# A change to a kernel

A Trainium2 kernel in raw Bass. Each change is traced through the code before it is run; then its result is given, and at the end why.

## The inputs

From the reference program:

~~~python
kernel_name = 'mk_adaln_d1_jaxref_r8_9aa6c8'
~~~

The reference program's inputs, by name, type and shape:

~~~text
L0_attn_u: float32 [4, 512, 256]
L0_attn_W_in: float32 [4640, 256]
L0_attn_conv_w: float32 [4352, 1, 4]
L0_attn_conv_b: float32 [4352]
L0_attn_z_bias: float32 [256]
L0_attn_D: float32 [32]
L0_attn_W_out: float32 [256, 256]
L0_ffn_W1: float32 [1024, 256]
L0_ffn_W2: float32 [256, 1024]
L0_ffn_W3: float32 [1024, 256]
L0_c: float32 [4, 256]
L0_wmod: float32 [256, 1536]
~~~

## The kernel

This version passes the check below. Parts that the changes do not touch are left out, as marked.

~~~python
from contextlib import ExitStack
import concourse.bass as bass
from concourse import mybir
F32 = mybir.dt.float32
F32R = mybir.dt.float32r
BF16 = mybir.dt.bfloat16
ALU = mybir.AluOpType
ACT = mybir.ActivationFunctionType
P = 128
B, L, D = 4, 512, 256
NH, HD, NS = 32, 8, 64
HID = 1024
TAPS = 4
KT = D // P
CH = L // P
TT = B * CH
JH = 4
NG = NH // JH
GT = 4
GC = JH * HD
NM = HID // P
# ... lines 22 to 31 stand in the diff
        def sem(name):
            return ctx.enter_context(nc.semaphore(name))
        ps = ctx.enter_context(nc.psum_tensor("ps", [P, 8, BANK], F32))
        ht_hi = sb("ht_hi", [P, KT, B * L], F32R)
        ht_lo = sb("ht_lo", [P, KT, B * L], F32R)
        x_tok = sb("x_tok", [P, TT, D], F32)
        cst = sb("cst", [P, 5, P], F32)
        ident, triu, strict, ones, hadamard = (cst[:, i, :] for i in range(5))
# ... lines 40 to 43 left out
        zb_sb = sb("zb_sb", [P, 2], F32)
        gates = sb("gates", [P, B, 2, D], F32)
        shift = sb("shift", [P, 2, KT, B], F32)
        scale1 = sb("scale1", [P, 2, KT, B], F32)
        stats = sb("stats", [P, CH, 6], F32)
        meanvar = sb("meanvar", [P, CH, 2], F32)
# ... lines 50 to 56 stand in the diff
        u_sb = sb("u_sb", [P, TT, D], F32, reg_a)
        xn = sb("xn", [P, 2, CH, D], F32, reg_a)
        wx_raw = sb("wx_raw", [P, 2, KT, P], F32, reg_a)
        wx_hi = sb("wx_hi", [P, 2, KT, P], F32R, reg_a)
        wx_lo = sb("wx_lo", [P, 2, KT, P], F32R, reg_a)
        h32 = sb("h32", [P, KT, L], F32, reg_a)
# ... lines 63 to 65 left out
        w2_hi = sb("w2_hi", [P, NM, D], F32R)
        w2_lo = sb("w2_lo", [P, NM, D], F32R)
        reg_b = ExitStack()
        c_sb = sb("c_sb", [P, KT, B], F32, reg_b)
        c_exp = sb("c_exp", [P, KT, B], F32, reg_b)
        c_silu = sb("c_silu", [P, KT, B], F32, reg_b)
# ... lines 72 to 80 stand in the diff
        wg_hi = sb("wg_hi", [P, GT, KT, P], F32R, reg_b)
        wg_lo = sb("wg_lo", [P, GT, KT, P], F32R, reg_b)
        cw_act = sb("cw_act", [P, GT, 2], F32, reg_b)
        cw_dve = sb("cw_dve", [P, GT, 3], F32, reg_b)
        p_slot = sb("p_slot", [P, TT, JH], F32, reg_b)
        acc = sb("acc", [P, 2, GT, L], F32, reg_b)
        decay = sb("decay", [P, JH, L], F32, reg_b)
        reg_c = ExitStack()
# ... lines 89 to 95 stand in the diff
        sp_a = sb("sp_a", [P, B, CH, NH], F32, reg_c)
        reg_c.close()
        mix = sb("mix", [P, JH, L], F32, reg_b)
        b_tok = sb("b_tok", [P, 2, 3 * P], F32, reg_b)
        yt_sb = sb("yt_sb", [2 * GC, L], F32, reg_b)
        xds = sb("xds", [P, 2, NV, GC], F32, reg_b)
        st_sb = sb("st_sb", [P, 2, 3, GC], F32, reg_b)
        xs = sb("xs", [P, 2, JH * (P + HD)], F32, reg_b)
        y_off = sb("y_off", [P, 3, GC], F32, reg_b)
        reg_b.close()
        hid_hi = sb("hid_hi", [P, NM, L], F32R)
        yv = sb("yv", [P, CH, D], F32)
        u2 = sb("u2", [P, CH, D], F32)
        sz = sb("sz", [P, KT, L], F32)
        gy = sb("gy", [P, KT, L], F32)
        hid_lo = sb("hid_lo", [P, NM, L], F32R)
        hid = sb("hid", [P, 2, L], F32)
        silu_sb = sb("silu_sb", [P, 2, L], F32)
        xn2 = sb("xn2", [P, CH, D], F32)
        h32b = sb("h32b", [P, KT, L], F32)
        h2_hi = sb("h2_hi", [P, KT, L], F32R)
        h2_lo = sb("h2_lo", [P, KT, L], F32R)
# ... lines 118 to 130 stand in the diff
        up_mm silu_done hid_done hhi2 hlo2 down_mm out_mul x2_done
        """.split()
        s = {n: sem(n) for n in names}
        block = ctx.enter_context(nc.Block())
        @block.sync
        def _(sp):
            def load(dst, src, name):
                sp.dma_start(dst, src).then_inc(s[name], 16)
            u_b = u.rearrange("(b c p) d -> b p c d", b=B, p=P)
            out_b = out.rearrange("(b c p) d -> b p c d", b=B, p=P)
            load(c_sb[:], c_t, "ld_c")
            load(u_sb[:, 0:CH, :], u_b[0], "ld_u0")
            load(cst[:], consts, "ld_cst")
            load(wmod_sb[:, :, 0:2 * D], wmod[:, :, 0:2 * D], "ld_wmod")
            load(wx_raw[:], w_x, "ld_wx")
            load(wa_raw[:], w_a, "ld_wa")
            load(conv_sb[:], conv, "ld_conv")
            for b in range(1, B):
# ... lines 149 to 165 stand in the diff
                if b:
                    sp.wait_ge(s["x1_done"], 2 * b)
                load(u2[:], u_b[b], "ld_res")
            for b in range(B):
                sp.wait_ge(s["x2_done"], SLOTS + CH * (b + 1))
                sp.dma_start(out_b[b], x_tok[:, b * CH:(b + 1) * CH, :]).then_inc(s["st_out"], 16)
            sp.wait_ge(s["st_out"], 16 * B)
        @block.tensor
        def _(pe):
            mm = nc.tensor.matmul
            def split_mm(o, w_hi, w_lo, x_hi, x_lo, first, last):
                mm(o, w_hi, x_hi, start=first, stop=False)
                mm(o, w_hi, x_lo, start=False, stop=False)
                return mm(o, w_lo, x_hi, start=False, stop=last)
            def modulation(kinds, bank):
                pe.wait_ge(s["c_silu_done"], 1)
                for k, kind in enumerate(kinds):
                    for m in range(KT):
                        o = ps[:, bank, (2 * k + m) * B:(2 * k + m + 1) * B]
                        for kt in range(KT):
                            i = mm(o, wmod_sb[:, kt, kind * D + m * P:kind * D + (m + 1) * P], c_silu[:, kt, :],
                                   start=(kt == 0), stop=(kt == KT - 1))
                i.then_inc(s["mod_mm"], 1)
            def norm_transposes(b):
# ... lines 190 to 192 left out
                for c in range(CH):
                    for kt in range(KT):
                        i = nc.tensor.transpose(ps[:, 2 + kt, c * P:(c + 1) * P],
                                                xn[:, b % 2, c, kt * P:(kt + 1) * P], ident)
                i.then_inc(s["lnT_mm"], 1)
            def gate_rows(b):
                if b < 2:
                    pe.wait_ge(s["h32_done"], KT * B)
                else:
                    pe.wait_ge(s["gate_ev"], b - 1)
# ... lines 203 to 206 left out
                i.then_inc(s["gate_mm"], 1)
# ... lines 208 to 237 left out
            pe.wait_ge(s["ld_cst"], 16)
            norm_transposes(0)
            pe.wait_ge(s["ld_wmod"], 16)
            modulation((0, 1), 0)
            pe.wait_ge(s["mod_ev"], 2)
# ... lines 243 to 251 left out
            pe.wait_ge(s["ld_wmod2"], 16)
            modulation((3, 4), 7)
            pe.wait_ge(s["c_rows_done"], KT * B)
# ... lines 255 to 258 left out
            pe.wait_ge(s["mod_ev"], 4)
            mm(ps[:, 7, :], triu, sp_a[:].rearrange("p b c h -> p (b c h)"), start=True,
               stop=True).then_inc(s["ptok_mm"], 1)
            pe.wait_ge(s["xtok_ev"], 2 * B)
            for c in range(CH - 1):
                for t in range(CH - 1 - c):
                    v = V0[c] + t
                    o = ps[:, 4 + v // 3, (v % 3) * B * NH:(v % 3 + 1) * B * NH]
                    i = mm(o, strict, sp_a[:, :, c, :], start=True, stop=(t == 0))
                    for k in range(t):
                        i = mm(o, ones, sp_a[:, :, c + 1 + k, :], start=False, stop=(k == t - 1))
# ... lines 270 to 283 stand in the diff
            def b_transposes(q, b, p, first):
                pe.wait_ge(s["taps"], 12 * q + 3 * (p + 1))
                if not first or p:
                    pe.wait_ge(s["bt_ev"], 2 * q + p)
                for c in range(CH - 1):
# ... lines 289 to 299 stand in the diff
                    pe.wait_ge(s["mixed"], 4 * q + 2 * p)
                for c in range(CH):
                    for a in range(2):
                        i = mm(ps[:, 2 + a, c * P:(c + 1) * P],
                               acc[NS * a:NS * (a + 1), b % 2, p, c * P:(c + 1) * P],
                               acc[NS * a:NS * (a + 1), b % 2, 2 + p, c * P:(c + 1) * P],
                               start=True, stop=True)
                        if c == CH - 1:
                            i.then_inc(s["score"], 1)
            def states(q, b):
                pe.wait_ge(s["bt_ev"], 2 * q + 2)
                pe.wait_ge(s["xds_done"], 3 * q + 3)
                for p in range(2):
                    for c in range(CH - 1):
                        n = CH - 1 - c
                        o = ps[:, 6, 3 * P + p * 48 + c * 16:3 * P + (p + 1) * 48]
                        i = mm(o, b_tok[:, p, c * P:(c + 1) * P],
                               xds[:, b % 2, V0[c]:V0[c] + n, 16 * p:16 * (p + 1)],
                               start=(c == 0), stop=(c == CH - 2))
                i.then_inc(s["state"], 1)
            def inter(q, b, first):
                pe.wait_ge(s["st_copy"], 2 * q + 2)
# ... lines 322 to 324 left out
                for c in range(1, CH):
                    for p in range(2):
                        i = mm(ps[GC:2 * GC, 7, c * P:(c + 1) * P], st_sb[:, p, c - 1, :],
                               acc[:, b % 2, 2 + p, c * P:(c + 1) * P], start=(p == 0), stop=(p == 1))
                i.then_inc(s["inter"], 1)
            def intra(q, b):
                pe.wait_ge(s["xs_done"], q + 1)
                pe.wait_ge(s["mixed"], 4 * q + 4)
# ... lines 333 to 338 left out
            def y_transposes(q):
                pe.wait_ge(s["yt_ev"], 2 * q + 2)
                pe.sem_inc(s["pe_waits"], 1)
# ... lines 342 to 346 left out
            def w2_transform(n):
                if n < 2:
                    pe.wait_ge(s["taps"], NG * B * GT * 3)
                else:
                    pe.wait_ge(s["mixed"], NG * B * JH)
                mm(ps[:, n, :], hadamard, stage[:, NM * D + n * BANK:NM * D + (n + 1) * BANK], start=True,
                   stop=True).then_inc(s["w2_mm"], 1)
            def z_project(b, zt):
                if not isinstance(b, int):
# ... lines 356 to 360 left out
                for kt in range(KT):
                    x0 = ht_hi[:, kt, bass.ds(b * L, L)]
                    x1 = ht_lo[:, kt, bass.ds(b * L, L)]
                    i = split_mm(ps[:, zt, :], wz_hi[:, zt, kt, :], wz_lo[:, zt, kt, :], x0, x1, kt == 0, kt == KT - 1)
                i.then_inc(s["z_mm"], 1)
            def step(g, b, gq=None, gr=None):
                bq, br = (b - 1) % B, (b - 2) % B
                q = gq * B + bq if gq is not None else None
                r = gr * B + br if gr is not None else None
                first = r is None
                project = g is not None
                if not project:
                    pe.wait_ge(s["bfly"], 6)
# ... lines 374 to 381 stand in the diff
                    w2_transform(0)
# ... lines 383 to 390 stand in the diff
                    proj(g, b, 1)
                else:
                    w2_transform(1)
                if r is not None:
                    y_transposes(r)
                if q is not None:
                    scores(q, bq, 1, first)
                if project:
                    proj(g, b, 2)
                else:
                    z_project(0, 0)
                if q is not None:
                    states(q, bq)
                if project:
                    proj(g, b, 3)
                else:
# ... lines 407 to 433 stand in the diff
                for b in range(B):
                    step(g, b, gq=(g - 1 if b == 0 else g), gr=(g - 1 if b < 2 else g))
            step(None, 0, gq=NG - 1, gr=NG - 1)
            intra(NG * B - 1, B - 1)
            def yT_transposes(b, bank):
                if isinstance(b, int):
                    src = x_tok[:, b * CH:(b + 1) * CH, :]
                    pe.wait_ge(s["y_done"], (NG - 1) * B + b + 1)
# ... lines 442 to 445 left out
                for kt in range(KT):
                    for c in range(CH):
                        i = nc.tensor.transpose(ps[:, bank + kt, c * P:(c + 1) * P], src[:, c, kt * P:(kt + 1) * P], ident)
                    i.then_inc(s["yT_mm"], 1)
            def out_project(b, bank):
                pe.wait_ge(s["gated"], KT * (b + 1))
                for c in range(CH):
                    for kt in range(KT):
                        i = mm(ps[:, bank + c // 2, (c % 2) * D:(c % 2 + 1) * D], gy[:, kt, c * P:(c + 1) * P],
# ... lines 455 to 457 left out
            def norm2_transposes(b):
                pe.wait_ge(s["xn2_done"], CH * (b + 1))
                for kt in range(KT):
                    for c in range(CH):
                        i = nc.tensor.transpose(ps[:, 6 + kt, c * P:(c + 1) * P], xn2[:, c, kt * P:(kt + 1) * P], ident)
                    i.then_inc(s["lnT2"], 1)
            def up(b, fronts):
# ... lines 465 to 467 left out
                for m in range(NM):
                    if m >= 2:
                        pe.wait_ge(s["hid_done"], b * NM + m - 1)
                    for half in range(2):
                        for kt in range(KT):
                            i = split_mm(ps[:, 2 * half + m % 2, :], w13_hi[:, m, half, kt, :],
# ... lines 474 to 476 left out
            def down(b, c):
# ... lines 478 to 480 left out
                for m in range(NM):
                    i = split_mm(ps[:, 4 + c % 2, 0:D], hid_hi[:, m, c * P:(c + 1) * P], hid_lo[:, m, c * P:(c + 1) * P],
                                 w2_hi[:, m, :], w2_lo[:, m, :], m == 0, m == NM - 1)
                i.then_inc(s["down_mm"], 1)
            def ffn_step(b, normed, ahead):
# ... lines 486 to 491 left out
                down(b, 0)
                if ahead:
                    yT_transposes(b + 2, 2)
                down(b, 1)
                if ahead:
# ... lines 497 to 503 stand in the diff
            y_transposes(NG * B - 1)
            pe.wait_ge(s["ld_wo"], 16)
            out_project(0, 4)
            z_project(1, 0)
            z_project(1, 1)
            pe.wait_ge(s["w2_split"], 4)
            yT_transposes(1, 2)
            pe.wait_ge(s["y_done"], NG * B)
            norm2_transposes(0)
            out_project(1, 2)
            with pe.Fori(0, B - 2) as b:
# ... lines 515 to 518 left out
        def _(act):
            af = nc.scalar.activation
            act.wait_ge(s["ld_c"], 16)
            af(c_exp[:], c_sb[:], ACT.Exp, scale=-1.0).then_inc(s["c_exp_done"], 1)
            def h_parts(b):
                act.wait_ge(s["lnT_mm"], b + 1)
                for kt in range(KT):
# ... lines 526 to 528 left out
                    af(h32[:, kt, :], ps[:, 2 + kt, :], ACT.Identity, bias=shift[:, 0, kt, b:b + 1],
                       scale=scale1[:, 0, kt, b:b + 1]).then_inc(s["h32_done"], 1)
                for kt in range(KT):
                    act.wait_ge(s["h32_done"], KT * b + kt + 1)
                    nc.scalar.copy(ht_hi[:, kt, b * L:(b + 1) * L], h32[:, kt, :]).then_inc(s["hhi_done"], 1)
# ... lines 534 to 540 left out
            def x_evacuate(b):
                for xt in range(2):
                    n = 2 * b + xt
                    act.wait_ge(s["xT_mm"], n + 1)
                    nc.scalar.copy(x_tok[:, b * CH:(b + 1) * CH, xt * P:(xt + 1) * P],
                                   ps[:, 4 + xt, :].rearrange("p (c m) -> p c m", c=CH)).then_inc(s["xtok_ev"], 1)
            act.wait_ge(s["mod_ev"], 2)
            act.wait_ge(s["ld_conv"], 16)
# ... lines 549 to 555 left out
            def gate_size(b):
                act.wait_ge(s["gate_mm"], b + 1)
                af(gates[:, b].rearrange("p k d -> p (k d)"), ps[:, 2 + b % 2, :], ACT.Abs).then_inc(s["gate_abs"], 1)
            act.wait_ge(s["a_mm"], 1)
            af(a_abs[:], ps[:, 6, :], ACT.Abs).then_inc(s["abs_done"], 1)
            act.wait_ge(s["abs_done"], 1)
            af(a_exp[:], a_abs[:], ACT.Exp, scale=-1.0).then_inc(s["aexp_done"], 1)
            act.wait_ge(s["aexp_done"], 1)
            af(a_exp[:], a_exp[:], ACT.Ln, bias=1.0).then_inc(s["aln_done"], 1)
            x_evacuate(B - 1)
            act.wait_ge(s["p_copy"], 1)
            af(e_tok[:].rearrange("p t h -> p (t h)"), ps[:, 7, :], ACT.Exp, scale=-1.0).then_inc(s["e_done"], 1)
            act.wait_ge(s["dk_mm"], 1)
            for k in range(2):
# ... lines 570 to 595 stand in the diff
                af(decay[:, j, :], decay[:, j, :], ACT.Exp, scale=-1.0).then_inc(s["exp_done"], 1)
            def inter_evacuate(r, start):
                act.wait_ge(s["inter"], r + 1)
                if not start:
                    act.wait_ge(s["y_tok"], r)
                nc.scalar.copy(yt_sb[GC:2 * GC, P:], ps[GC:2 * GC, 7, P:]).then_inc(s["yt_ev"], 1)
            def intra_evacuate(r):
                act.wait_ge(s["intra"], r + 1)
                nc.scalar.copy(yt_sb[0:GC, :], ps[0:GC, 7, :]).then_inc(s["yt_ev"], 1)
            def w2_upper(n):
                act.wait_ge(s["w2_mm"], n + 1)
                nc.scalar.copy(w2_hi[:, 2 * n:2 * n + 2, :].rearrange("p m d -> p (m d)"),
                               ps[:, n, :]).then_inc(s["w2_hi_done"], 1)
            def step(g, b, attend=True, project=True, gq=None, gr=None, first=False):
                bq = (b - 1) % B
                q = gq * B + bq if attend else None
                first_r = isinstance(gr, int) and gr == 0 and b == 2
                if project and b == 0:
                    if attend:
                        act.wait_ge(s["tap0"], g * (GT * B))
                    nc.scalar.copy(cw_act[:], conv_sb[:, bass.ds(g * GT, GT), TAPS - 1:TAPS + 1]).then_inc(s["cwa"], 1)
                if project and b == 1:
                    act.wait_ge(s["exp_done"], g * 4 * B) if not (isinstance(g, int) and g == 0) else None
                    nc.scalar.mul(p_slot[:], p_tok[:, :, bass.ds(g * JH, JH)], -1.0).then_inc(s["p_sl"], 1)
                    act.wait_ge(s["p_sl"], g + 1)
                if attend:
                    b_evacuate(q, 0)
                    decays(q, bq, 0, first)
                if gr is not None:
                    inter_evacuate(gr * B + (b - 2) % B, first_r)
                if project:
                    if b == 0:
                        act.wait_ge(s["cwa"], g + 1)
# ... lines 629 to 631 left out
                if attend:
                    decays(q, bq, 1, first)
                if gr is not None:
                    intra_evacuate(gr * B + (b - 2) % B)
                if attend:
                    decays(q, bq, 2, first)
# ... lines 638 to 642 left out
                if attend:
                    decays(q, bq, 3, first)
# ... lines 645 to 647 left out
            act.wait_ge(s["xT_mm"], 2 * B)
            nc.scalar.copy(cw_act[:], conv_sb[:, 0:GT, TAPS - 1:TAPS + 1]).then_inc(s["cwa"], 1)
            act.wait_ge(s["cwa"], 1)
            last_tap(0, 0, 0)
            last_tap(0, 0, 1)
            gate_size(2)
# ... lines 654 to 659 stand in the diff
                for b in range(B):
                    step(g, b, gq=(g - 1 if b == 0 else g), gr=(g - 1 if b < 2 else g))
            step(None, 0, gq=NG - 1, gr=NG - 1, project=False)
            def silu_gate(b):
                for zt in range(2):
                    act.wait_ge(s["z_mm"], 2 * b + zt + 1)
                    if not (isinstance(b, int) and b == 0):
                        act.wait_ge(s["gated"], KT * (b - 1) + zt + 1)
                    af(sz[:, zt, :], ps[:, zt, :], ACT.Silu, bias=zb_sb[:, zt:zt + 1]).then_inc(s["silu_z"], 1)
            def h2_parts(b):
                for kt in range(KT):
                    act.wait_ge(s["lnT2"], KT * b + kt + 1)
                    af(h32b[:, kt, :], ps[:, 6 + kt, :], ACT.Identity, bias=shift[:, 1, kt, bass.ds(b, 1)],
                       scale=scale1[:, 1, kt, bass.ds(b, 1)]).then_inc(s["h32b_done"], 1)
                for kt in range(KT):
                    act.wait_ge(s["h32b_done"], KT * b + kt + 1)
                    nc.scalar.copy(h2_hi[:, kt, :], h32b[:, kt, :]).then_inc(s["h2hi_done"], 1)
            def hidden(b):
                for m in range(NM):
                    n = b * NM + m
                    act.wait_ge(s["up_mm"], n + 1)
                    af(silu_sb[:, m % 2, :], ps[:, m % 2, :], ACT.Silu).then_inc(s["silu_done"], 1)
                    act.wait_ge(s["hid_done"], n + 1)
                    nc.scalar.copy(hid_hi[:, m, :], hid[:, m % 2, :]).then_inc(s["hhi2"], 1)
            act.wait_ge(s["ld_zb"], 16)
            inter_evacuate(NG * B - 1, False)
            silu_gate(0)
            intra_evacuate(NG * B - 1)
# ... lines 688 to 699 left out
        def _(dve):
            ts = nc.vector.tensor_scalar
            tt = nc.vector.tensor_tensor
            stt = nc.vector.scalar_tensor_tensor
            dve.wait_ge(s["c_exp_done"], 1)
            ts(c_exp[:], c_exp[:], 1.0, None, ALU.add).then_inc(s["c_one"], 1)
            dve.wait_ge(s["c_one"], 1)
            nc.vector.reciprocal(c_exp[:], c_exp[:]).then_inc(s["c_rec"], 1)
            dve.wait_ge(s["c_rec"], 1)
            tt(c_silu[:], c_sb[:], c_exp[:], ALU.mult).then_inc(s["c_silu_done"], 1)
            dve.wait_ge(s["c_silu_done"], 1)
            def normalise(src, dst, n, names):
# ... lines 712 to 714 left out
                for c in range(CH):
                    dve.wait_ge(s[st], n * CH + c + 1)
                    dve.sem_inc(s["dve_waits"], 1)
# ... lines 718 to 729 left out
            def taps(a, bank, w, name, n, between=()):
                for k in range(TAPS - 1):
                    d = k + 1
                    if k:
                        dve.wait_ge(s[name], n + k)
                    stt(a[:, d:], ps[:, bank, 0:L - d], w[:, TAPS - 1 - d:TAPS - d], a[:, d:], ALU.mult,
                        ALU.add).then_inc(s[name], 1)
                    if k < len(between):
                        between[k]()
# ... lines 739 to 743 left out
            def modulation(n):
                dve.wait_ge(s["mod_mm"], n + 1)
                mod = ps[:, 7 * n, 0:2 * KT * B].rearrange("p (k m b) -> p k m b", k=2, m=KT)
                nc.vector.tensor_copy(shift[:, n], mod[:, 0]).then_inc(s["mod_ev"], 1)
                ts(scale1[:, n], mod[:, 1], 1.0, None, ALU.add).then_inc(s["mod_ev"], 1)
            def gate_rows(b):
                gp = ps[:, 2 + b % 2, :]
                gt = gates[:, b].rearrange("p k d -> p (k d)")
                sign = xn[:, b % 2, 0:2, :].rearrange("p c d -> p (c d)")
                dve.wait_ge(s["gate_abs"], b + 1)
                if b < 2:
                    dve.wait_ge(s["lnT_mm"], B)
                else:
                    dve.wait_ge(s["gate_ev"], b - 1)
                ts(sign, gp, 0.0, 2.0, ALU.is_ge, ALU.mult).then_inc(s["gate_sign"], 1)
                ts(gt, gt, 0.25, None, ALU.max).then_inc(s["gate_sign"], 1)
                dve.wait_ge(s["gate_sign"], 2 * b + 2)
                stt(gt, sign, -1.0, gt, ALU.add, ALU.mult).then_inc(s["gate_ev"], 1)
            norm1(0)
            dve.wait_ge(s["ld_wx"], 16)
            nc.vector.tensor_copy(wx_hi[:], wx_raw[:]).then_inc(s["wx_split"], 1)
            dve.wait_ge(s["wx_split"], 1)
            tt(wx_lo[:], wx_raw[:], wx_hi[:].bitcast(F32), ALU.subtract).then_inc(s["wx_split"], 1)
            modulation(0)
            dve.wait_ge(s["ld_wa"], 16)
            nc.vector.tensor_copy(wa_hi[:], wa_raw[:]).then_inc(s["wa_split"], 1)
            dve.wait_ge(s["wa_split"], 1)
            tt(wa_lo[:], wa_raw[:], wa_hi[:].bitcast(F32), ALU.subtract).then_inc(s["wa_split"], 1)
            norm1(1)
            for kt in range(KT):
                for b in range(B):
                    nc.vector.tensor_copy(c_rows[:, kt, b, :],
# ... lines 776 to 782 stand in the diff
                dve.wait_ge(s["ld_conv"], 16)
                x_taps(b)
            dve.wait_ge(s["aln_done"], 1)
            stt(sp_a[:].rearrange("p b c h -> p (b c h)"), ps[:, 6, :], 0.0, a_exp[:], ALU.max,
                ALU.add).then_inc(s["sp_done"], 1)
# ... lines 788 to 802 stand in the diff
                dve.wait_ge(s["score"], 4 * q + j + 1)
                dve.wait_ge(s["masked"], 4 * q + j + 1)
                if not first:
                    dve.wait_ge(s["intra"], q)
                tt(mix[:, j, :], ps[:, 2 + j % 2, :], decay[:, j, :], ALU.mult).then_inc(s["mixed"], 1)
# ... lines 808 to 814 stand in the diff
                    src = ps[NS * a:NS * (a + 1), 6, 3 * P:3 * P + 96].rearrange("n (p t w) -> n p t w", p=2, t=3)
                    for p in range(2):
                        k = 2 * HD * p + HD * a
                        i = nc.vector.tensor_copy(st_sb[NS * a:NS * (a + 1), p, :, k:k + HD],
                                                  src[:, p, :, HD * a:HD * (a + 1)])
                    i.then_inc(s["st_copy"], 1)
            def y_combine(gq, q, b):
                x = x_tok[:, b * CH:(b + 1) * CH, bass.ds(gq * GC, GC)]
                x_later = x_tok[:, b * CH + 1:(b + 1) * CH, bass.ds(gq * GC, GC)]
                y = ps[:, 7, 0:2 * P].rearrange("p (c k w) -> p c k w", c=CH, k=2)
                def from_earlier():
                    dve.wait_ge(s["y_tok"], q + 1)
                    e = e_tok[:, b * CH + 1:(b + 1) * CH, bass.ds(gq * JH, JH)]
                    tt(y_off[:].rearrange("p c (j e) -> p c j e", j=JH),
                       y[:, 1:, 1].rearrange("p c (j e) -> p c j e", j=JH),
                       e.unsqueeze(3).to_broadcast([P, 3, JH, HD]), ALU.mult).then_inc(s["yoff_done"], 1)
                def inside():
                    dve.wait_ge(s["xd_done"], q + 1)
                    tt(x, y[:, :, 0], x, ALU.add).then_inc(s["y_mid"], 1)
                def total():
                    dve.wait_ge(s["yoff_done"], q + 1)
                    dve.wait_ge(s["y_mid"], q + 1)
                    tt(x_later, x_later, y_off[:], ALU.add).then_inc(s["y_done"], 1)
                return from_earlier, inside, total
            def w2_lower(n):
# ... lines 840 to 842 left out
                tt(w, ps[:, n, :], h.bitcast(F32), ALU.subtract).then_inc(s["w2_split"], 1)
            def step(g, b, attend=True, project=True, gq=None, gr=None, first=False):
                bq = (b - 1) % B
                q = gq * B + bq if attend else None
                if project and b == 0:
                    if attend:
                        dve.wait_ge(s["taps"], g * (3 * GT * B))
                    nc.vector.tensor_copy(cw_dve[:], conv_sb[:, bass.ds(g * GT, GT), 0:3]).then_inc(s["cwd"], 1)
                if project:
                    if b == 0:
                        dve.wait_ge(s["cwd"], g + 1)
# ... lines 854 to 872 left out
            nc.vector.tensor_copy(cw_dve[:], conv_sb[:, 0:GT, 0:3]).then_inc(s["cwd"], 1)
            dve.wait_ge(s["cwd"], 1)
# ... lines 875 to 886 left out
            def gate(b):
                for kt in range(KT):
# ... lines 889 to 893 left out
                    tt(gy[:, kt, :], ps[:, bank + kt, :], sz[:, kt, :], ALU.mult).then_inc(s["gated"], 1)
            def residual1(b):
# ... lines 896 to 898 left out
                for h in range(2):
# ... lines 900 to 904 left out
                    tt(ga_out[:, h], o, ga, ALU.mult).then_inc(s["res_mul"], 1)
# ... lines 906 to 910 left out
            def norm2(b):
                dve.wait_ge(s["ld_c"], 16)
# ... lines 913 to 916 left out
            def h2_low(b):
                for kt in range(KT):
                    dve.wait_ge(s["h2hi_done"], KT * b + kt + 1)
                    tt(h2_lo[:, kt, :], h32b[:, kt, :], h2_hi[:, kt, :].bitcast(F32),
                       ALU.subtract).then_inc(s["h2lo_done"], 1)
            def hidden(b):
                for m in range(NM):
# ... lines 924 to 926 left out
                    tt(hid[:, m % 2, :], ps[:, 2 + m % 2, :], silu_sb[:, m % 2, :], ALU.mult).then_inc(s["hid_done"], 1)
# ... lines 928 to 930 left out
            def hidden_low(n, m):
                dve.wait_ge(s["hhi2"], n + 1)
                tt(hid_lo[:, m, :], hid[:, m % 2, :], hid_hi[:, m, :].bitcast(F32), ALU.subtract).then_inc(s["hlo2"], 1)
            def residual2(b, c):
# ... lines 935 to 939 left out
                tt(t, ps[:, 4 + c % 2, 0:D].unsqueeze(1), gates[:, bass.ds(b, 1), 1, :], ALU.mult).then_inc(s["out_mul"], 1)
                dve.wait_ge(s["out_mul"], SLOTS + n + 1)
                tt(x, x, t, ALU.add).then_inc(s["x2_done"], 1)
# ... lines 943 to 968 left out
            with dve.Fori(0, B - 2) as b:
# ... lines 970 to 973 left out
        def _(pool):
            gp = nc.gpsimd
            def await_unit(name, value):
                pool.wait_ge(s[name], value)
                pool.sem_inc(s["pool_waits"], 1)
            gp.memset(minus_half[:], -0.5).then_inc(s["half_set"], 1)
            pool.wait_ge(s["half_set"], 1)
            def split_tile(g, t):
                n = (g * GT + t) * 2
                gp.tensor_copy(wg_hi[:, t], wg_raw[:, t]).then_inc(s["w_split"], 1)
                await_unit("w_split", n + 1)
                gp.tensor_tensor(wg_lo[:, t], wg_raw[:, t], wg_hi[:, t].bitcast(F32), ALU.subtract).then_inc(s["w_split"], 1)
            def inverse_root(n, eps_name, name):
                await_unit(eps_name, n + 1)
                gp.tensor_tensor(rstd[:], vareps[:], minus_half[:], ALU.pow).then_inc(s[name], 1)
            def h_low(b):
                for kt in range(KT):
                    pool.wait_ge(s["hhi_done"], KT * b + kt + 1)
                    gp.tensor_tensor(ht_lo[:, kt, b * L:(b + 1) * L], h32[:, kt, :],
                                     ht_hi[:, kt, b * L:(b + 1) * L].bitcast(F32), ALU.subtract).then_inc(s["hlo_done"], 1)
            inverse_root(0, "eps1", "rs")
            for b in range(B):
                if b + 1 < B:
                    inverse_root(b + 1, "eps1", "rs")
                h_low(b)
# ... lines 999 to 1006 stand in the diff
            gp.tensor_tensor(wz_lo[:], wz_raw[:], wz_hi[:].bitcast(F32), ALU.subtract).then_inc(s["wz_split"], 1)
            pool.wait_ge(s["ld_d"], 16)
            def scale_x(gq, q, b, first, second):
                if not first:
                    await_unit("state", q)
                for c in range(CH - 1):
                    n = CH - 1 - c
                    xc = x_tok[:, b * CH + c:b * CH + c + 1, bass.ds(gq * GC, GC)]
                    x4 = xc.rearrange("p t (j e) -> p t j e", j=JH).to_broadcast([P, n, JH, HD])
                    d4 = dec[:, V0[c]:V0[c] + n, b, bass.ds(gq * JH, JH)].unsqueeze(3).to_broadcast([P, n, JH, HD])
                    o4 = xds[:, b % 2, V0[c]:V0[c] + n, :].rearrange("p t (j e) -> p t j e", j=JH)
                    gp.tensor_tensor(o4, x4, d4, ALU.mult).then_inc(s["xds_done"], 1)
                if not (first or second):
                    await_unit("intra", q - 1)
                x = x_tok[:, b * CH:(b + 1) * CH, bass.ds(gq * GC, GC)]
                own = xs[:, b % 2].rearrange("p (j n) -> p j n", j=JH)[:, :, 0:P]
                own = own.rearrange("p j (c w) -> p c j w", c=CH)[:, :, :, 0:HD]
                gp.tensor_copy(own, x.rearrange("p c (j e) -> p c j e", j=JH)).then_inc(s["xs_done"], 1)
                await_unit("xs_done", q + 1)
                await_unit("xds_done", 3 * q + 3)
                x4 = x.rearrange("p c (j e) -> p c j e", j=JH)
                d4 = d_sb[:, bass.ds(gq * JH, JH)].unsqueeze(1).unsqueeze(3).to_broadcast([P, CH, JH, HD])
                gp.tensor_tensor(x4, x4, d4, ALU.mult).then_inc(s["xd_done"], 1)
            def mask(q, j):
                await_unit("exp_done", 4 * q + j + 1)
                v = decay[:, j, :].rearrange("p (c l) -> p c l", c=CH)
                gp.affine_select(out=v, in_=v, compare_op=ALU.is_ge, fill=0.0, base=0, pattern=[[0, CH], [1, P]],
                                 channel_multiplier=-1).then_inc(s["masked"], 1)
            def step(g, b, gq, first=False, split=False):
                bq = (b - 1) % B
# ... lines 1037 to 1040 left out
                if split:
                    await_unit("ld_wg", (g + 2) * 16)
                    for t in range(2):
                        await_unit("proj", (g * B + B - 1) * GT + t + 1)
# ... lines 1045 to 1047 left out
                if split:
                    for t in range(2, 4):
                        await_unit("proj", (g * B + B - 1) * GT + t + 1)
                        split_tile(g + 1, t)
            pool.wait_ge(s["dec_done"], 1)
# ... lines 1053 to 1055 left out
            for b in range(1, B):
                step(0, b, 0, first=(b == 1), split=(b == B - 1))
                if b == 1:
# ... lines 1059 to 1061 left out
                    pool.wait_ge(s["gate_ev"], B)
                for m in range(3 * (b - 1), min(3 * b, NM)):
                    gp.tensor_copy(w13_hi[:, m], w13r[:, m]).then_inc(s["w13_hi_done"], 1)
                    pool.wait_ge(s["w13_hi_done"], m + 1)
                    gp.tensor_tensor(w13_lo[:, m], w13r[:, m], w13_hi[:, m].bitcast(F32),
                                     ALU.subtract).then_inc(s["w13_split"], 1)
# ... lines 1068 to 1071 left out
            def butterfly(k):
# ... lines 1073 to 1077 left out
                gp.tensor_tensor(dst[:, :, 0], src[:, :, 0], src[:, :, 1], ALU.add).then_inc(s["bfly"], 1)
                gp.tensor_tensor(dst[:, :, 1], src[:, :, 0], src[:, :, 1], ALU.subtract).then_inc(s["bfly"], 1)
# ... lines 1080 to 1086 left out
            def y_values(b):
                gp.tensor_copy(yv[:], x_tok[:, bass.ds(b * CH, CH), :]).then_inc(s["yv_done"], 1)
# ... lines 1089 to 1094 left out
def _layout(i):
# ... lines 1096 to 1099 left out
    nb = NH * NS
# ... lines 1101 to 1103 left out
    bt = tiles(w_in[D:D + nb]).reshape(P, NG, 2, KT, P)
    ct = tiles(w_in[D + nb:D + 2 * nb]).reshape(P, NG, 2, KT, P)
    taps = np.concatenate([conv_w, f["L0_attn_conv_b"][:, None]], axis=1)
    xc = taps[:D].reshape(2, P, TAPS + 1)
    bc = taps[D:D + nb].reshape(NG, 2, P, TAPS + 1)
    cc = taps[D + nb:].reshape(NG, 2, P, TAPS + 1)
    groups = np.concatenate([bc, cc], axis=1).reshape(NG * GT, P, TAPS + 1)
    w1, w3 = (tiles(f[n]) for n in ("L0_ffn_W1", "L0_ffn_W3"))
    n = np.arange(P)
    had = np.array([[1.0]])
    while len(had) < P:
        had = np.block([[had, had], [had, -had]])
    consts = np.stack([np.eye(P), n[:, None] <= n[None, :], n[:, None] > n[None, :], np.ones((P, P)),
                       had / np.sqrt(HID)], axis=1).astype(np.float32)
    return {
        "u": f["L0_attn_u"].reshape(B * L, D),
        "w_bc": np.concatenate([bt, ct], axis=2).transpose(1, 0, 2, 3, 4),
# ... lines 1121 to 1123 left out
        "conv": np.concatenate([groups, xc], axis=0).transpose(1, 0, 2),
        "d_rows": np.broadcast_to(f["L0_attn_D"], (P, NH)),
        "z_bias": f["L0_attn_z_bias"].reshape(2, P).T,
        "w_out": k_major(f["L0_attn_W_out"]),
        "w13": np.stack([w1, w3], axis=2).reshape(P, -1),
        "w2": f["L0_ffn_W2"].T.reshape(NM, P, D).transpose(1, 0, 2).reshape(P, -1),
# ... lines 1130 to 1136 stand in the diff
    import concourse.bacc as _bacc
    from concourse import mybir as _mybir
    from concourse.bass_utils import run_bass_kernel_spmd as _run
    nc = _bacc.Bacc("TRN2", target_bir_lowering=False, num_devices=1)
    arrays, args = {}, []
    for name, a in _layout(inputs).items():
        a = _np.ascontiguousarray(a)
# ... lines 1144 to 1149 stand in the diff
~~~

## The check

Each version is built for the chip and then run in the instruction-level simulator with its race detector on. The run must end, and the outputs must be finite and agree with the reference within bounds. A version can fail by a data race, a semaphore race, a deadlock, NaN or inf, wrong values, a read of memory that it has not written, or a refusal by the build. The simulator fills memory that was never written with NaN and refuses most reads of bytes that still belong to an earlier tile.

## Change 1, to the kernel above

~~~diff
--- before.py
+++ after.py
@@ -22,10 +22,11 @@
 BANK = 512
 EPS = 1e-5
 SLOTS = 2
+PROJ_BANK = [0, 1, 4, 5]
 V0 = [0, 3, 5]
 NV = 6
 def adaln_ssm_ffn_kernel(nc, u, w_bc, w_x, w_a, w_z, conv, d_rows, z_bias, w_out, w13, w2, c_t, wmod,
-                         consts, head_hot, out):
+                         consts, out, sums_d):
     with ExitStack() as ctx:
         def sb(name, shape, dt, where=ctx):
             return where.enter_context(nc.sbuf_tensor(name, shape, dt))
@@ -50,7 +51,6 @@
         vareps = sb("vareps", [P, CH], F32)
         rstd = sb("rstd", [P, CH], F32)
         minus_half = sb("minus_half", [P, CH], F32)
-        ident_bf = sb("ident_bf", [P, P], BF16)
         stage = sb("stage", [P, 2 * NM * D], F32)
         reg_a = ExitStack()
         wmod_sb = sb("wmod_sb", [P, KT, 6 * D], F32, reg_a)
@@ -72,9 +72,7 @@
         p_tok = sb("p_tok", [P, TT, NH], F32, reg_b)
         e_tok = sb("e_tok", [P, TT, NH], F32, reg_b)
         dec = sb("dec", [P, NV, B, NH], F32, reg_b)
-        pT = sb("pT", [3 * NH, TT * P], BF16, reg_b)
-        sel = sb("sel", [3 * NH, NH, P], BF16, reg_b)
-        hot_sb = sb("hot_sb", [3 * NH, NH], F32, reg_b)
+        sums = sb("sums", [P, JH, L], F32, reg_b)
         conv_sb = sb("conv_sb", [P, NG * GT + 2, TAPS + 1], F32, reg_b)
         d_sb = sb("d_sb", [P, NH], F32, reg_b)
         wg_raw = sb("wg_raw", [P, GT, KT, P], F32, reg_b)
@@ -89,7 +87,7 @@
         c_rows = sb("c_rows", [P, KT, B, P], F32, reg_c)
         a_abs = sb("a_abs", [P, TT * NH], F32, reg_c)
         a_exp = sb("a_exp", [P, TT * NH], F32, reg_c)
-        parts = sb("parts", [P, TT, 3, NH], BF16, reg_c)
+        sums_t = sb("sums_t", [P, L], F32, reg_c)
         wa_raw = sb("wa_raw", [P, KT, NH], F32, reg_c)
         wa_hi = sb("wa_hi", [P, KT, NH], F32R, reg_c)
         wa_lo = sb("wa_lo", [P, KT, NH], F32R, reg_c)
@@ -118,13 +116,13 @@
         ga_out = stage[:, 0:4 * D].rearrange("p (n c d) -> p n c d", n=2, c=2)
         gb_out = stage[:, 4 * D:6 * D].rearrange("p (n c d) -> p n c d", n=2, c=1)
         names = """
-        ld_c ld_wmod ld_wmod2 ld_u0 ld_u1 ld_u2 ld_u3 ld_cst ld_wx ld_wa ld_conv ld_hot sel_done ld_d ld_wg ld_wz ld_zb ld_wo
+        ld_c ld_wmod ld_wmod2 ld_u0 ld_u1 ld_u2 ld_u3 ld_cst ld_wx ld_wa ld_conv ld_sum0 ld_sum1 ld_sum2 ld_sum3 st_sums ld_d ld_wg ld_wz ld_zb ld_wo
         ld_w13 ld_w2 ld_res st_out
-        c_exp_done c_one c_rec c_silu_done c_rows_done mod_mm mod_ev gate_mm gate_abs gate_sign gate_ev ident_done
+        c_exp_done c_one c_rec c_silu_done c_rows_done mod_mm mod_ev gate_mm gate_abs gate_sign gate_ev
         bnst bnag eps1 rs half_set xn_done lnT_mm h32_done hhi_done hlo_done wx_split wa_split wz_split
         xp_mm xtap xtaps xT_mm xtok_ev a_mm abs_done aexp_done aln_done sp_done ptok_mm dk_mm
-        e_done dec_done p_copy part_step parts_done pT_mm pT_ev st_zero
-        wraw_free w_split cwa cwd p_sl pool_waits dve_waits pe_waits proj tap0 taps bt bt_ev csb diff_done exp_done score mixed state st_copy masked
+        e_done dec_done p_copy sumsT_mm sumsT_ev st_zero
+        wraw_free w_split cwa cwd p_sl pool_waits dve_waits pe_waits proj tap0 taps bt bt_ev diff_done exp_done score mixed state st_copy masked
         xds_done xs_done xd_done inter intra yt_ev y_tok xs_zero yoff_done y_mid y_done
         w13_hi_done w13_split bfly w2_mm w2_hi_done w2_split
         yv_done z_mm yT_mm silu_z gated oproj res_mul x1_done bn2 ag2 eps2 rs2 xn2_done lnT2 h32b_done h2hi_done h2lo_done
@@ -149,17 +147,39 @@
                 load(u_sb[:, b * CH:(b + 1) * CH, :], u_b[b], f"ld_u{b}")
             load(wg_raw[:], w_bc[0], "ld_wg")
             load(wmod_sb[:, :, 2 * D:], wmod[:, :, 2 * D:], "ld_wmod2")
-            load(hot_sb[:], head_hot, "ld_hot")
             load(d_sb[:], d_rows, "ld_d")
             load(wz_raw[:], w_z, "ld_wz")
             load(zb_sb[:], z_bias, "ld_zb")
             load(wo_sb[:], w_out, "ld_wo")
             load(stage[:], w13, "ld_w13")
-            with sp.Fori(1, NG) as g:
+            sp.wait_ge(s["sumsT_ev"], 1)
+            for c in range(CH):
+                sp.dma_start(sums_d.rearrange("(b h) (c l) -> c h b l", b=B, c=CH)[c],
+                             sums_t[c * NH:(c + 1) * NH, :].rearrange("h (b l) -> h b l", b=B)).then_inc(s["st_sums"], 16)
+            sp.wait_ge(s["st_sums"], 16 * CH)
+            def load_sums(g, b, first=False):
+                q = g * B + b
+                for j in range(JH):
+                    if not first:
+                        sp.wait_ge(s["diff_done"], 4 * q + j - 3)
+                    row = sums_d[bass.ds(b * NH + g * JH + j, 1), :]
+                    sp.dma_start(sums[:, j, :], row.to_broadcast([P, L])).then_inc(s[f"ld_sum{j}"], 16)
+            def load_group(g):
                 sp.wait_ge(s["w_split"], g * (2 * GT))
                 sp.dma_start(wg_raw[:], w_bc[bass.ds(g, 1)].rearrange("a p t k m -> p (a t) k m")).then_inc(s["ld_wg"], 16)
+            load_sums(0, 0, first=True)
+            load_group(1)
+            for b in range(1, B):
+                load_sums(0, b)
             sp.wait_ge(s["w13_split"], NM)
             load(stage[:, 0:NM * D], w2, "ld_w2")
+            with sp.Fori(1, NG - 1) as g:
+                for b in range(B):
+                    load_sums(g, b)
+                    if b == 1:
+                        load_group(g + 1)
+            for b in range(B):
+                load_sums(NG - 1, b)
             sp.wait_ge(s["xd_done"], NG * B)
             sp.wait_ge(s["proj"], NG * B * GT)
             for b in range(B):
@@ -270,14 +290,12 @@
             i.then_inc(s["dk_mm"], 1)
             def proj(g, b, t):
                 n = (g * B + b) * GT + t
-                if isinstance(g, int) and g == 0 and b == 0 and t < 2:
-                    pass
-                else:
-                    pe.wait_ge(s["taps"], (n - 1) * 3)
+                if not (isinstance(g, int) and g == 0 and b == 0):
+                    pe.wait_ge(s["taps"], (n - GT + 1) * 3)
                 if b == 0:
                     pe.wait_ge(s["w_split"], (g * GT + t) * 2 + 2)
                 for kt in range(KT):
-                    i = split_mm(ps[:, t % 2, :], wg_hi[:, t, kt, :], wg_lo[:, t, kt, :],
+                    i = split_mm(ps[:, PROJ_BANK[t], :], wg_hi[:, t, kt, :], wg_lo[:, t, kt, :],
                                  ht_hi[:, kt, b * L:(b + 1) * L], ht_lo[:, kt, b * L:(b + 1) * L],
                                  kt == 0, kt == KT - 1)
                 i.then_inc(s["proj"], 1)
@@ -289,11 +307,6 @@
                     i = nc.tensor.transpose(ps[:, 6, c * P:(c + 1) * P],
                                             acc[:, b % 2, p, c * P:(c + 1) * P], ident)
                 i.then_inc(s["bt"], 1)
-            def running_sums(g, q, b, j, first):
-                if not first or j >= 2:
-                    pe.wait_ge(s["diff_done"], 4 * q + j - 1)
-                mm(ps[:, 4 + j % 2, :], sel[:, bass.ds(g * JH + j, 1), :].rearrange("p a m -> p (a m)"),
-                   pT[:, b * L:(b + 1) * L], start=True, stop=True).then_inc(s["csb"], 1)
             def scores(q, b, p, first):
                 pe.wait_ge(s["taps"], 12 * q + 3 * (3 + p))
                 if not first or p:
@@ -374,8 +387,6 @@
                     pe.wait_ge(s["wz_split"], 2)
                 if q is not None:
                     b_transposes(q, bq, 0, first)
-                    running_sums(gq, q, bq, 0, first)
-                    running_sums(gq, q, bq, 1, first)
                 if project:
                     proj(g, b, 0)
                 else:
@@ -383,8 +394,6 @@
                 if r is not None:
                     intra(r, br)
                 if q is not None:
-                    running_sums(gq, q, bq, 2, first)
-                    running_sums(gq, q, bq, 3, first)
                     scores(q, bq, 0, first)
                     b_transposes(q, bq, 1, first)
                 if project:
@@ -407,27 +416,26 @@
                     z_project(0, 1)
                 if q is not None:
                     inter(q, bq, first)
+            pe.wait_ge(s["p_copy"], 1)
+            for b in range(B):
+                i = nc.tensor.transpose(ps[:, 6, b * P:(b + 1) * P],
+                                        p_tok[:, b * CH:(b + 1) * CH, :].rearrange("p c h -> p (c h)"), ident)
+            i.then_inc(s["sumsT_mm"], 1)
             pe.wait_ge(s["xtaps"], 3 * 2 * B)
             proj(0, 0, 0)
             proj(0, 0, 1)
-            pe.wait_ge(s["parts_done"], 1)
-            pe.wait_ge(s["e_done"], 1)
-            part_ps = ps[:, 6:8, :].rearrange("p k n -> p (k n)").bitcast(BF16)
-            for t in range(TT):
-                i = nc.tensor.transpose(part_ps[0:3 * NH, t * P:(t + 1) * P],
-                                        parts[:, t, :, :].rearrange("p k h -> p (k h)"), ident_bf[:])
-            i.then_inc(s["pT_mm"], 1)
             gate_rows(2)
             gate_rows(3)
+            pe.wait_ge(s["dec_done"], 1)
             proj(0, 0, 2)
             proj(0, 0, 3)
-            pe.wait_ge(s["pT_ev"], 2)
+            pe.wait_ge(s["sumsT_ev"], 1)
+            pe.wait_ge(s["e_done"], 1)
             pe.wait_ge(s["gate_ev"], B)
             pe.wait_ge(s["dec_done"], 1)
             pe.wait_ge(s["p_copy"], 1)
             pe.wait_ge(s["st_zero"], 1)
             pe.wait_ge(s["xs_zero"], 1)
-            pe.wait_ge(s["sel_done"], 1)
             for b in range(1, B):
                 step(0, b, gq=0, gr=(None if b == 1 else 0))
             with pe.Fori(1, NG) as g:
@@ -497,7 +505,7 @@
                     out_project(b + 2, 2)
                 down(b, 2)
                 down(b, 3)
-            pe.wait_ge(s["diff_done"], NG * B * JH)
+            pe.wait_ge(s["taps"], NG * B * GT * 3)
             yT_transposes(0, 4)
             w2_transform(2)
             w2_transform(3)
@@ -570,26 +578,24 @@
                 i = af(dec[:, 3 * k:3 * k + 3, :, :].rearrange("p v b h -> p (v b h)"), ps[:, 4 + k, 0:3 * B * NH],
                        ACT.Exp, scale=-1.0)
             i.then_inc(s["dec_done"], 1)
+            act.wait_ge(s["sumsT_mm"], 1)
+            nc.scalar.copy(sums_t[:], ps[:, 6, :]).then_inc(s["sumsT_ev"], 1)
             gate_size(0)
             gate_size(1)
-            act.wait_ge(s["pT_mm"], 1)
-            for k in range(2):
-                nc.scalar.copy(pT[:, k * 1024:(k + 1) * 1024],
-                               ps[0:3 * NH, 6 + k, :].bitcast(BF16)).then_inc(s["pT_ev"], 1)
             def last_tap(g, b, t):
                 n = (g * B + b) * GT + t
                 act.wait_ge(s["proj"], n + 1)
-                af(acc[:, b % 2, t, :], ps[:, t % 2, :], ACT.Identity, bias=cw_act[:, t, 1:2],
+                af(acc[:, b % 2, t, :], ps[:, PROJ_BANK[t], :], ACT.Identity, bias=cw_act[:, t, 1:2],
                    scale=cw_act[:, t, 0:1]).then_inc(s["tap0"], 1)
             def b_evacuate(q, p):
                 act.wait_ge(s["bt"], 2 * q + p + 1)
                 nc.scalar.copy(b_tok[:, p, :], ps[:, 6, 0:3 * P]).then_inc(s["bt_ev"], 1)
             def decays(q, b, j, first):
-                act.wait_ge(s["csb"], 4 * q + j + 1)
+                act.wait_ge(s[f"ld_sum{j}"], 16 * (q + 1))
                 if not first:
                     act.wait_ge(s["mixed"], 4 * q + j - 3)
                 for c in range(CH):
-                    i = af(decay[:, j, c * P:(c + 1) * P], ps[:, 4 + j % 2, c * P:(c + 1) * P], ACT.Relu,
+                    i = af(decay[:, j, c * P:(c + 1) * P], sums[:, j, c * P:(c + 1) * P], ACT.Relu,
                            bias=p_slot[:, b * CH + c, j:j + 1])
                 i.then_inc(s["diff_done"], 1)
                 act.wait_ge(s["diff_done"], 4 * q + j + 1)
@@ -654,6 +660,7 @@
             gate_size(3)
             last_tap(0, 0, 2)
             last_tap(0, 0, 3)
+            act.wait_ge(s["st_sums"], 16 * CH)
             for b in range(1, B):
                 step(0, b, gq=0, gr=(None if b == 1 else 0), first=(b == 1))
             with act.Fori(1, NG) as g:
@@ -776,7 +783,6 @@
                                           c_silu[:, kt, b:b + 1].to_broadcast([P, P])).then_inc(s["c_rows_done"], 1)
             nc.vector.memset(st_sb[:], 0.0).then_inc(s["st_zero"], 1)
             nc.vector.memset(xs[:], 0.0).then_inc(s["xs_zero"], 1)
-            nc.vector.tensor_copy(ident_bf[:], ident).then_inc(s["ident_done"], 1)
             for b in range(B):
                 if b + 2 < B:
                     norm1(b + 2)
@@ -788,15 +794,6 @@
             modulation(1)
             dve.wait_ge(s["ptok_mm"], 1)
             nc.vector.tensor_copy(p_tok[:].rearrange("p t h -> p (t h)"), ps[:, 7, :]).then_inc(s["p_copy"], 1)
-            dve.wait_ge(s["p_copy"], 1)
-            rest = a_abs[:].rearrange("p (t h) -> p t h", h=NH)
-            nc.vector.tensor_copy(parts[:, :, 0, :], p_tok[:]).then_inc(s["part_step"], 1)
-            dve.wait_ge(s["part_step"], 1)
-            tt(rest, p_tok[:], parts[:, :, 0, :], ALU.subtract).then_inc(s["part_step"], 1)
-            dve.wait_ge(s["part_step"], 2)
-            nc.vector.tensor_copy(parts[:, :, 1, :], rest).then_inc(s["part_step"], 1)
-            dve.wait_ge(s["part_step"], 3)
-            tt(parts[:, :, 2, :], rest, parts[:, :, 1, :], ALU.subtract).then_inc(s["parts_done"], 1)
             gate_rows(0)
             gate_rows(1)
             def mix_head(q, j, first):
@@ -808,7 +805,7 @@
             def conv_tile(g, b, t, between=()):
                 n = (g * B + b) * GT + t
                 dve.wait_ge(s["tap0"], n + 1)
-                taps(acc[:, b % 2, t, :], t % 2, cw_dve[:, t, :], "taps", 3 * n, between)
+                taps(acc[:, b % 2, t, :], PROJ_BANK[t], cw_dve[:, t, :], "taps", 3 * n, between)
             def copy_states(q, first):
                 dve.wait_ge(s["state"], q + 1)
                 for a in range(2):
@@ -999,8 +996,6 @@
             pool.wait_ge(s["ld_wg"], 16)
             for t in range(GT):
                 split_tile(0, t)
-            pool.wait_ge(s["ld_hot"], 16)
-            gp.tensor_copy(sel[:], hot_sb[:].unsqueeze(2).to_broadcast([3 * NH, NH, P])).then_inc(s["sel_done"], 1)
             pool.wait_ge(s["ld_wz"], 16)
             gp.tensor_copy(wz_hi[:], wz_raw[:]).then_inc(s["wz_split"], 1)
             pool.wait_ge(s["wz_split"], 1)
@@ -1130,7 +1125,6 @@
         "c_t": f["L0_c"].T.reshape(KT, P, B).transpose(1, 0, 2),
         "wmod": f["L0_wmod"].reshape(KT, P, 6 * D).transpose(1, 0, 2),
         "consts": consts,
-        "head_hot": np.tile(np.eye(NH, dtype=np.float32), (3, 1)),
     }
 def kernel(**inputs):
     import numpy as _np
@@ -1144,6 +1138,7 @@
         arrays[f"in_{name}"] = a
         args.append(nc.dram_tensor(f"in_{name}", a.shape, _mybir.dt.from_np(a.dtype), kind="ExternalInput").ap())
     args.append(nc.dram_tensor("out_0", (B * L, D), _mybir.dt.float32, kind="ExternalOutput").ap())
+    args.append(nc.dram_tensor("running_sums", (B * NH, L), _mybir.dt.float32).ap())
     adaln_ssm_ffn_kernel(nc, *args)
     r = _run(nc, [arrays], core_ids=[0])
     return r.results[0]["out_0"].reshape(B, L, D)
~~~

### Trace

1. The hunks in order.
- Constants and signature: `PROJ_BANK = [0, 1, 4, 5]`; `head_hot` goes, `sums_d` (DRAM) comes last.
- `ident_bf`, `pT`, `sel`, `hot_sb` go; `sums` [P,4,512] F32 enters reg_b. In reg_c `parts` is replaced by `sums_t` [P,512] F32.
- Semaphores: eight removed (`ld_hot`, `sel_done`, `csb`, `pT_mm` and others), seven added (`ld_sum0..3`, `st_sums`, `sumsT_mm`, `sumsT_ev`).
- SP: stores `sums_t` to `sums_d`, loads broadcast rows into `sums`, and interleaves the `wg_raw` loads.
- PE: `proj` uses four banks with a new wait; `running_sums` goes; four transposes into bank 6; waits move; the tail waits on `taps` instead of `diff_done`.
- ACT: copies bank 6 to `sums_t`; `decays` reads `sums`; waits for `st_sums`.
- DVE and Pool lose the `parts` and `sel` work; `conv_tile` follows the new banks. The host adds the DRAM tensor.

2. Layout of reg_c. Relative offsets: c_rows 0, a_abs 4096, a_exp 6144, sums_t 8192..10240, wa_* to 11008, sp_a 11008..13056. After `reg_c.close()`: mix 0..8192, b_tok 8192..11264, yt_sb ..13312, xds ..14848, then st_sb and xs. Does something overwrite `sums_t` while its DMA still reads it? Only b_tok overlaps it. `b_evacuate` on ACT writes b_tok, and it runs after `act.wait_ge(s["st_sums"], 16 * CH)`. Four DMAs share that semaphore, but 64 is the full total, so all have landed. The early DVE memsets of st_sb and xs lie above 13056, clear of reg_c. sp_a no longer reaches xds.

3. Layout of reg_b shrinks by 12416 − 8192 = 4224 bytes, so the late tensors overlay other owners. New offsets: sums 7264..15456, wg_raw 16288, wg_hi 20384, wg_lo 24480..28576, cw_* to 28656, p_slot 28672..28928, acc to 45312, decay to 53504, mix to 61696, b_tok to 64768, yt_sb to 66816, y_off at 73472.
- u2 (20480..24576) now covers wg_hi and a little wg_lo. SP waits `proj` at `NG * B * GT` before loading u2; closed.
- sz (24576..28672) covers wg_lo, cw_act and cw_dve. `silu_gate` waits `z_mm`; PE issues `z_project(0, 0)` after `w2_transform(0)`, which waits for all taps. Matmuls complete in order, so every reader is finished. `sz` ends where p_slot begins; p_slot is read only by ACT, whose decays wait `diff_done`.
- gy (28672..32768) covers p_slot and acc tiles 0 and 1 of half 0. `gate` multiplies the transposed y from `yT_transposes`, PE work after the last steps; PE readers of acc precede it. The printed `sz` operand also needs `silu_z`.
- hid_hi covers sums; its first write needs `up_mm`, long after the last `ld_sum` wait in `decays`.
- hid_lo and hid over decay, silu_sb and xn2 over mix, h32b over yt_sb, h2_lo over y_off all lie behind `out_project`, `norm2_transposes` or `up_mm`; `pe.wait_ge(s["y_done"], NG * B)` covers y_off.
- yv over wg_raw and wg_hi: Pool's last masks need `exp_done`, behind PE's last `bt`, behind the last proj. The start wait of `y_values` is left out, but Pool's own order suffices if it follows those masks.

4. Bank 6 in the prologue. PE waits `p_copy`, then transposes p_tok in four 128-column pieces. Can ACT or DVE still read the earlier bank 6? ACT's read ends at `abs_done`, waited by ACT before `a_exp`; `sp_a` comes from that and from bank 6 and feeds `ptok_mm`, without which `p_copy` cannot come. PE's wait on `sp_done` itself stands in omitted lines. The next bank 6 writer, `b_transposes`, comes after `pe.wait_ge(s["sumsT_ev"], 1)`. Closed. The transpose is fp32 to fp32 with fp32 `ident`, legal as the Trainium skill on PSUM has transposes writing their input dtype.

5. Values. Transposed piece b gives row (c,h), column (b,l). SP stores for each c `sums_t[c*32:(c+1)*32]` as h b l into `(b h) (c l) -> c h b l`. Row b*32+h, column c*128+l therefore holds token (b,c,l), head h. `load_sums` reads row `b * NH + g * JH + j`: exactly the head and batch of slot j. All 128×512 elements are written before `st_sums` 64, and SP waits for it before reading; the DMA page's read-after-write rule is met.

6. `sums` slots. Loading (q,j) waits `diff_done >= 4q+j-3`, the completion of decay (q−1,j). For q=1,j=0: 1. For q=1,j=3: 4. For q=31,j=3: 124, decay (30,3). ACT waits `ld_sum{j} >= 16(q+1)`. Each j has its own semaphore, and its next DMA starts only after the consumer of the previous one finished, so no partial count from a later DMA can meet an earlier wait. The 4 chunk activations share one increment on the last; the skill calls ScalarE's queue strict FIFO. Closed.

7. Projection banks. `proj` n reuses the bank of n−4, whose taps end at (n−3)*3 = `(n - GT + 1) * 3`. n=4: 3; n=10: 21; n=127: 372. Taps on a tile wait its `tap0`, so ACT has read too. For n=0,1 `xtaps` 24 guards banks 0 and 1; for n=2,3 `dec_done` guards banks 4 and 5, last read by ACT. `last_tap` and `conv_tile` use the same `PROJ_BANK`. Does the looser wait let ACT overwrite acc too soon? acc[b%2] belonged to b−2, whose PE reads end with `inter` in step b−1, before proj of step b. Closed.

8. Tail. `yT_transposes(0, 4)` writes banks 4 and 5, now proj banks. `pe.wait_ge(s["taps"], NG * B * GT * 3)` = 384 covers every reader there. The removed `diff_done` wait guarded banks that decays no longer read.

9. Could SP stall the others in a cycle? Prologue: `sumsT_ev` needs `p_copy`, PE's transposes and ACT's copy; all SP loads these need were issued before. ACT's copy precedes `gate_size(0)`, and PE has issued the transposes before `gate_rows(2)` waits for gate_ev. `load_group(1)` waits w_split 8, done by Pool's opening loop. `load_sums(0,3)` waits decays of q=2, in step(0,3). `w13_split` 8 then needs Pool after its step b=3, whose masks need only q≤2 and whose group-1 split needs ld_wg 32, already issued. Step(1,0) uses q=3, already loaded.

10. Middle trip g=4: `load_sums(4,0)` needs q=15, used in step(4,0); after (4,1) the load of group 5 waits w_split 40, group 4's splits from step (3,3). Pool wants group 5 at the end of group 4. Last trip g=6 loads group 7; then `load_sums(7, b)` follows. No cycle. Moving the w2 load ahead of later groups keeps its `w13_split` guard on stage.

11. Removed blocks: waits on `csb`, `parts_done`, `pT_mm`, `pT_ev`, `sel_done` go with their producers. PE's lost `diff_done` throttle protected banks 4 and 5 only as printed; bank 7's guards in `inter` and `intra` are partly omitted and cannot be checked. `e_done` is still waited before the first step touches bank 7. DMA endpoints are SBUF and DRAM; a source may repeat. The call without `kind` rests on the builder's default.

12. Forecast: a pass is expected. The riskiest new access is the repeated DMA into `sums`, closed by `sp.wait_ge(s["diff_done"], 4 * q + j - 3)` against ACT's `ld_sum` wait; next comes the overlay of sums_t by b_tok, closed by ACT's `st_sums` wait. The remaining doubt lies in omitted bank 7 guards and shifted overlays.

Verdict before the run: it passes the check (chance of passing: 84 in 100).

### Result

The version passed the check.

## Why change 1 passed

A near version failed with a data race:

~~~text
RaceCondition: Single-core race (core 0)
WRITE(b_tok) without proper synchronization with prior op READ(sums_t) that updates st_sums to 16, but this WRITE only waited on st_sums >= 0. The prior op is SDMA packets on HWDGE queue of SP (qSPDynamicHW) engines 0,1,2,3,4,5,6,7,8,9,10,11,12,13,14,15 (#17 on engine 0).
Prior Instruction I-70 :  SP DMACopy wait:S[sumsT_ev]>=1 out=[dt.float32@running_sums_set:[[512, 32], [16384, 4], [1, 128]]] in=[dt.float32@sums_t_set:[[512, 32], [128, 4], [1, 128]]] queue=qSPDynamicHW mode=Copy oob_is_err=True cce_op=AluOpType.bypass single_packet=False ant_dge_precooked=True  update:S[st_sums]+=16
[cut]
~~~

From that version to this one:

~~~diff
--- before.py
+++ after.py
@@ -661,4 +661,5 @@
             last_tap(0, 0, 2)
             last_tap(0, 0, 3)
+            act.wait_ge(s["st_sums"], 16 * CH)
             for b in range(1, B):
                 step(0, b, gq=0, gr=(None if b == 1 else 0), first=(b == 1))
~~~

The tightest new overlap is in SBUF. `sums_t` occupies bytes 8192 to 10240 of `reg_c`. After `reg_c.close()`, `b_tok` occupies 8192 to 11264 from the same start. SP's four stores read `sums_t` after `sumsT_ev`, while ACT goes on to `b_evacuate`, which writes `b_tok`.

The PE's `sumsT_ev` wait orders nothing here: it shows the copy into `sums_t` is complete, not that the DMAs have read it. The `ld_sum` wait in `decays` would imply that the stores landed, but `b_evacuate(q, 0)` runs before the first `decays`. The only order is `act.wait_ge(s["st_sums"], 16 * CH)`: 64, the full total of four stores of 16.

The near version differs only by lacking that line. Its message names `WRITE(b_tok)` against `READ(sums_t)` by I-70, the SP copy that brings `st_sums` to 16, and says the write waited only on `st_sums >= 0`. The write is likely `b_evacuate` in `step(0, 1)`.

The deciding rule comes from the code and the Trainium skill's DMA page: only the full completion count shows that a transfer is finished. The later reuse of `sums` is held by `diff_done` and one `ld_sum` semaphore per slot.

The trace in hindsight. The forecast was right. Step 2 decided it: it found that `b_tok` overlaps `sums_t` and named ACT's wait for all 64, the very line missing in the near version. Step 12 put the broadcast loads into `sums` first and this overlay second; the near run failed on the overlay. One sentence is too narrow: step 2's "Only b_tok overlaps it" holds only until `reg_b.close()`. By the printed sizes, `h32b` then lies at 61440 to 65536 from the start of `reg_b` and covers the bytes of `sums_t` (61696 to 63744) too; ACT writes it in `h2_parts`, after the same `st_sums` wait, so the conclusion stands. The 4224-byte shift, 124 for the last `sums` wait, 372 for the last projection and 384 taps all hold. Steps 3, 4, 10 and 11 lean partly on left-out lines: the start of `y_values`, the `sp_done` wait, Pool's split inside the loop, and the bank 7 guards. The pass settles those doubts for the simulator only; a chip was not run.

To carry over. When a change adds a DMA that reads a buffer in a closed region, find the first write by each later owner of those bytes, and check that its engine waits for the full completion count of every such DMA, or passes a wait that implies it, before that write, not merely for the data the DMA was given.
